# A change to a kernel

A Trainium2 kernel in raw Bass. Each change is traced through the code before it is run; then its result is given, and at the end why.

## The inputs

From the reference program:

~~~python
kernel_name = 'mk_adaln_ffn_d2_seqx_r4_a27a66'
~~~

The reference program's inputs, by name, type and shape:

~~~text
x: float32 [32, 64, 1024]
cond_128: float32 [32, 128]
fside_S_0: float32 [64]
L0_cond_weight: float32 [64, 16, 9]
L0_cond_c_weight: float32 [64, 128]
L0_ffn_w_up_codes: int32 [2818048]
L0_ffn_w_up_absmax: float32 [44032]
L0_ffn_b_up: float32 [2752]
L0_ffn_w_up_lora_a: float32 [1024, 16]
L0_ffn_w_up_lora_b: float32 [16, 2752]
L0_ffn_w_down_codes: int32 [2818048]
L0_ffn_w_down_absmax: float32 [44032]
L0_ffn_b_down: float32 [1024]
L0_ffn_w_down_lora_a: float32 [2752, 16]
L0_ffn_w_down_lora_b: float32 [16, 1024]
L1_cond_W0: float32 [128, 128]
L1_cond_b0: float32 [128]
L1_cond_W1: float32 [128, 128]
L1_cond_b1: float32 [128]
L1_cond_W2: float32 [128, 8]
L1_cond_b2: float32 [8]
L1_cond_weight: float32 [8, 64, 64, 1]
L1_cond_bias_k: float32 [8, 64]
L1_ffn_gate_w: float32 [8, 1024]
L1_ffn_gate_b: float32 [8]
L1_ffn_expert_w: float32 [8, 1024, 1024]
L1_ffn_expert_b: float32 [8, 1024]
~~~

## The kernel

This version passes the check below. Parts that the changes do not touch are left out, as marked.

~~~python
from contextlib import ExitStack
import concourse.bass as bass
import numpy as np
from concourse import mybir
F32 = mybir.dt.float32
F32R = mybir.dt.float32r
I32 = mybir.dt.int32
U32 = mybir.dt.uint32
ALU = mybir.AluOpType
ACT = mybir.ActivationFunctionType
AX = mybir.AxisListType
P = 128
B, CH, L = 32, 64, 1024
GROUPS, TAPS = 4, 9
GC = CH // GROUPS
J = P // GC
MB = L // J + 1
N = B * CH
HID = 2752
NT = -(-HID // P)
UNITS = NT // 2
CHUNK = 512
NC = N // CHUNK
CB = CHUNK // CH
JOBS = NC * UNITS
WT = 4 * UNITS
KT = L // P
R = 16
RS = 32
RK = 3 * RS
# ... lines 31 to 37 stand in the diff
SC = NS * ST // P
WIN = 4
# ... lines 40 to 58 left out
def wait(eng, sem, value):
    if isinstance(value, int) and value <= 0:
        return
    eng.wait_ge(sem, value)
# ... lines 63 to 68 left out
def program(nc, x_nat, x_conv, toep, cond_t, ctx_w_t, chan_bias, codes_up, codes_dn, am_up, am_dn, bias_up,
# ... lines 70 to 73 left out
    ctx = ExitStack()
    with ctx:
        def sem(name):
# ... lines 77 to 83 stand in the diff
        ident = sb(ctx, "ident", [P, P])
        ones = sb(ctx, "ones", [P, P])
        att_t = sb(ctx, "att_t", [E, B])
        logits = sb(ctx, "logits", [P, TILES, E])
        aggb = sb(ctx, "aggb", [P, TILES])
        gbs = sb(ctx, "gbs", [P, 1])
        pick = sb(ctx, "pick", [P, E])
# ... lines 91 to 133 stand in the diff
        z32 = sb(dyn, "z32", [P, 2, L])
        sb(dyn, "hidden_rest", [P, 2 * L])
        gts = sb(dyn, "gts", [P, KT, GQ])
        zt = sb(dyn, "zt", [P, L])
        bdg = sb(dyn, "bdg", [P, 2, P])
# ... lines 139 to 143 left out
        lora = sb(late, "lora", [RK, L], F32R)
        lora_t = sb(late, "lora_t", [RK, 2, P], F32R)
        lora_raw = sb(late, "lora_raw", [RK, P])
# ... lines 147 to 154 stand in the diff
        zth = sb(moe, "zth", [P, 2, KT, ST], F32R)
        ztl = sb(moe, "ztl", [P, 2, KT, ST], F32R)
        wraw = sb(moe, "wraw", [P, KT, L])
# ... lines 158 to 165 left out
        before = sb(moe, "before", [P, E, E])
# ... lines 167 to 187 left out
        xidx = sb(moe, "xidx", [P, 4], I32)
        moe.close()
# ... lines 190 to 202 stand in the diff
        lora_in, lora_split, lora_high_ready, lora_ready = (sem(n) for n in (
            "lora_in", "lora_split", "lora_high_ready", "lora_ready"))
        am_in = sem("am_in")
        head_ready, term_ready, term_added, scaled, ab_mm, w_ready, wh_ready, wl_ready = (sem(n) for n in (
            "head_ready", "term_ready", "term_added", "scaled", "ab_mm", "w_ready", "wh_ready", "wl_ready"))
        x1_in = [sem(f"x1_in{i}") for i in range(KT)]
        x1_used = sem("x1_used")
        up_mm, relu_done, hh_ready, hl_ready = sem("up_mm"), sem("relu_done"), sem("hh_ready"), sem("hl_ready")
        dn_mm, acc_added = sem("dn_mm"), sem("acc_added")
        bdg_in = [sem(f"bdg_in{i}") for i in range(2)]
# ... lines 213 to 226 left out
        xb_ready, y_ready = sem("xb_ready"), sem("y_ready")
        out_done = [sem(f"out_done{i}") for i in range(2)]
        act_passed, pool_passed, dve_passed = sem("act_passed"), sem("pool_passed"), sem("dve_passed")
        def whole(n):
            return wf[:, n // 4 % 2, n % 4]
        def high_part(n):
            return wh[:, 1 - n // 4 % 2, n % 4]
# ... lines 234 to 253 stand in the diff
                sp.dma_start(codes[:, n % 2], src[bass.ds(i * 4 + 2 * (n // 4) + n % 2, 1)].rearrange(
                    "a p n -> p (a n)")).then_inc(codes_in[n % 2], 16)
            def load_lora(i, n):
                wait(sp, lora_ready, i * 8 + n)
                src = lora_up_b if n % 4 < 2 else lora_dn_at
                sp.dma_start(lora_raw[:], src[bass.ds(i * 4 + 2 * (n // 4) + n % 2, 1)].rearrange(
                    "a r n -> (a r) n")).then_inc(lora_in, 16)
            def load_scales(i, n):
                t = i * 4 + 2 * (n // 4) + n % 2
                wait(sp, scaled, i * 8 + n)
                if n % 4 < 2:
                    sp.dma_start(am[:, 0:P].rearrange("p (o n) -> p o n", o=1), am_up[bass.ds(t, 1)].rearrange(
                        "a k (o n) -> (a k) o n", o=1).broadcast_to([16, 8, P])).then_inc(am_in, 16)
                else:
# ... lines 268 to 276 stand in the diff
                    else:
                        sp.wait_ge(up_mm, i * 8 + q)
                    sp.dma_start(ring[:, kt].rearrange("p s t -> p (s t)").bitcast(F32),
# ... lines 280 to 303 stand in the diff
                    if not isinstance(i, int) or i == 0 or k < 7:
                        load_codes(i, k + 5)
# ... lines 306 to 325 stand in the diff
                    wait(sp, wlr_ready, i * 16 + (8 * par + kt - 7))
                    sp.dma_start(wraw[:, kt], exp_w[bass.ds(e, 1), :, kt].rearrange("a p n -> p (a n)")).then_inc(wraw_in[kt], 16)
                wait(sp, xb_ready, i * 2 + (par - 1))
                sp.dma_start(ebs[:, par], exp_b[bass.ds(e, 1)].broadcast_to([P, L])).then_inc(eb_in[par], 16)
            sp.wait_ge(tiles_ready, 1)
# ... lines 331 to 335 left out
        def _(pool):
            last_row = pool.to_reg(N - 1)
            nc.gpsimd.memset(ident[:], 0.0).then_inc(ident_ready, 1)
            nc.gpsimd.memset(ones[:], 1.0).then_inc(ones_ready, 1)
# ... lines 340 to 367 stand in the diff
                    pool.dma_start(z_dram[bass.ds(i * 2 * P + k * P, P)], z32[:, k]).then_inc(z_stored[k], 16)
            pool.wait_ge(acc_added, TILES * UNITS)
# ... lines 370 to 407 left out
            def tile(i, s):
                left = NS if not isinstance(i, int) else NS - 2 * i - s
                if left > 3:
                    gather_z(i, s + 3)
                scatter(i, s)
                if left > 2:
                    gather_x(i, s + 2)
# ... lines 415 to 422 left out
            tile(NS // 2, 0)
            pool.wait_ge(out_done[0], 32 * (NS // 2 + 1))
# ... lines 425 to 443 stand in the diff
                    wait(act, dn_mm, i * 32 + 4 * (4 * unit + 4))
                look(whole(n), n, 0).then_inc(head_ready, 1)
            def ramps(i, n, terms):
                for m in terms:
                    e = NCH * n + m - 1
                    wait(act, term_added, i * (8 * NCH) + e - 1)
                    look(term[:, e % 2], n, m).then_inc(term_ready, 1)
            def lora_high(i, n):
                act.wait_ge(lora_in, i * 128 + 16 * (n + 1))
                wait(act, ab_mm, i * 8 + n - 1)
                nc.scalar.activation(lora_t[:, n % 2], lora_raw[:], ACT.Copy).then_inc(lora_high_ready, 1)
            def high(i, n):
                act.wait_ge(w_ready, i * 8 + n + 1)
                nc.scalar.activation(high_part(n), whole(n), ACT.Copy).then_inc(wh_ready, 1)
            def relu(i, q):
                act.wait_ge(up_mm, i * 8 + q + 1)
                act.sem_inc(act_passed, 1)
                for s in range(2):
                    nc.scalar.activation(bank[s], bank[s], ACT.Relu,
                                         bias=bup[:, bass.ds(i * 4 + 2 * (q // 4) + s, 1)]).then_inc(relu_done, 1)
                wait(act, dn_mm, i * 32 + 4 * (q - 1))
                act.wait_ge(relu_done, i * 16 + 2 * (q + 1))
# ... lines 466 to 518 stand in the diff
                relu(UNITS // 2, k + 1)
            act.wait_ge(aggb_ready, 2)
            def z_bias(i, p):
                act.wait_ge(z_mm, i * 2 + p + 1)
                wait(act, z_stored[p % 2], i * 16 + 16 * (p // 2))
                wait(act, z_tr, i * 2 + p - 1)
# ... lines 525 to 550 left out
                expert(i, 0, (i, 1))
                expert(i, 1, (i + 1, 0))
# ... lines 553 to 589 stand in the diff
                    dve.wait_ge(term_ready, i * (8 * NCH) + e + 1)
                    if m == 1:
# ... lines 592 to 605 left out
            def add_lora(i, n):
                dve.wait_ge(ab_mm, i * 8 + n + 1)
                dve.wait_ge(scaled, i * 8 + n + 1)
                nc.vector.tensor_tensor(whole(n), whole(n), pair[1][:], ALU.add).then_inc(w_ready, 1)
            def lora_low(i, n):
                dve.wait_ge(lora_high_ready, i * 8 + n + 1)
                nc.vector.tensor_tensor(lora_t[2 * RS:RK, n % 2], lora_raw[2 * RS:RK], lora_t[2 * RS:RK, n % 2],
                                        ALU.subtract).then_inc(lora_ready, 1)
            def low(i, n):
                dve.wait_ge(wh_ready, i * 8 + n + 1)
                nc.vector.tensor_tensor(low_part(n), whole(n), high_part(n), ALU.subtract).then_inc(wl_ready, 1)
            def hidden_low(i, q):
                dve.wait_ge(hh_ready, i * 8 + q + 1)
                h = 2 * (q % 2)
                nc.vector.tensor_tensor(hl[:, h:h + 2], pair[0][:].rearrange("p (s t) -> p s t", s=2), hh[:, h:h + 2],
                                        ALU.subtract).then_inc(hl_ready, 1)
            def add_down(i, q, j):
                dve.wait_ge(dn_mm, i * 32 + 4 * q + j + 1)
                if isinstance(i, int) and i == 0 and q < NC:
                    dve.wait_ge(acc_in[q], 16 * CT)
                else:
# ... lines 627 to 697 stand in the diff
                    scale(i, k + 4)
                    add_down(i, k, 2)
# ... lines 700 to 822 left out
        def _(pe):
            mm = nc.tensor.matmul
            def three(ps, ah, al, bh, bl, first, last):
                mm(ps, ah, bh, start=first, stop=False)
                mm(ps, ah, bl, start=False, stop=False)
# ... lines 828 to 864 stand in the diff
                wait(pe, w_ready, i * 8 + n)
                for h in range(2):
                    if n % 4 < 2:
                        for c in range(4):
                            ins = mm(bank[2 + h][:, c * P:(c + 1) * P], lora[:, (4 * h + c) * P:(4 * h + c + 1) * P],
                                     lora_t[:, n % 2], start=True, stop=True)
                    else:
                        ins = mm(bank[2 + h], lora_t[:, n % 2], lora[:, h * 512:(h + 1) * 512], start=True, stop=True)
                ins.then_inc(ab_mm, 1)
            def up(i, q, between=None):
# ... lines 875 to 889 stand in the diff
                    if kt == 3 and between:
                        lora_product(*between)
                return ins
            def down(i, q, between=None):
# ... lines 894 to 896 left out
                for j in range(CT):
                    wait(pe, acc_added, i * 32 + 4 * q + j - 1)
                    c = slice(j * P, (j + 1) * P)
                    for dh in range(2):
                        d = slice(dh * 512, (dh + 1) * 512)
                        for s in range(2):
                            n = 4 * (q // 4) + 2 + s
                            ins = three(bank[4 + 2 * (j % 2) + dh], hh[:, 2 * hp + s, c], hl[:, 2 * hp + s, c],
                                        high_part(n)[:, d], low_part(n)[:, d], s == 0, s == 1)
# ... lines 906 to 936 stand in the diff
                    ins = mm(bank[4 * (p % 2) + h], bdg[:, p % 2], rows, start=True, stop=True)
                ins.then_inc(z_mm, 1)
            def z_transposed(i, p):
                pe.wait_ge(z_ready, i * 2 + p + 1)
                wait(pe, zt_ready, i * 2 + p)
# ... lines 942 to 1007 left out
def layouts(x, cond_128, fside_S_0, L0_cond_weight, L0_cond_c_weight, L0_ffn_w_up_codes, L0_ffn_w_up_absmax,
# ... lines 1009 to 1017 left out
    x_conv = xp.reshape(B, GROUPS, GC, MB, J).transpose(2, 4, 0, 1, 3).reshape(P, B, GROUPS, MB)
    w = L0_cond_weight.reshape(GROUPS, GC, GC, TAPS)
    toep = np.zeros((GC, J, 2, GROUPS, J, GC), w.dtype)
# ... lines 1021 to 1030 left out
    kern = L1_cond_weight[..., 0]
    bias_up = padded(L0_ffn_b_up, 0, NT * P)
    bias_up[HID] = 1.0
    cd.reshape(NT * P, L)[HID] = len(NF4) - 1
    ad.reshape(2 * NT, L)[HID // 64] = L0_ffn_b_down
    lora_a = padded(L0_ffn_w_down_lora_a, 0, NT * P).reshape(NT, P, R).transpose(0, 2, 1)
# ... lines 1037 to 1050 stand in the diff
def kernel(**inputs):
    import concourse.bacc as bacc
    from concourse.bass_utils import run_bass_kernel_spmd
# ... lines 1054 to 1061 left out
~~~

## The check

Each version is built for the chip and then run in the instruction-level simulator with its race detector on. The run must end, and the outputs must be finite and agree with the reference within bounds. A version can fail by a data race, a semaphore race, a deadlock, NaN or inf, wrong values, a read of memory that it has not written, or a refusal by the build. The simulator fills memory that was never written with NaN and refuses most reads of bytes that still belong to an earlier tile.

## Change 1, to the kernel above

~~~diff
--- before.py
+++ after.py
@@ -31,7 +31,7 @@
 E = 8
 TILES = N // P
 CT = TILES // NC
-CONV_ORDER = (1, 2, 3, 0)
+HB = B // 2
 GQ = 32
 ST = 256
 NS = (N + E * (ST - 1)) // ST
@@ -77,7 +77,7 @@
             return ctx.enter_context(nc.semaphore(name))
         def sb(stack, name, shape, dt=F32):
             return stack.enter_context(nc.sbuf_tensor(name, shape, dt))
-        bd_dram = nc.dram_tensor("pair_kernels", (TILES, P, P), F32, kind="Internal").ap()
+        bd_dram = nc.dram_tensor("batch_kernels", (B, CH, CH), F32, kind="Internal").ap()
         x1_dram = nc.dram_tensor("x1_parts", (NC, KT, P, 2 * CHUNK), F32, kind="Internal").ap()
         z_dram = nc.dram_tensor("z_rows", (N, L), F32, kind="Internal").ap()
         x_dram = nc.dram_tensor("x_rows", (N, L), F32, kind="Internal").ap()
@@ -91,43 +91,46 @@
         late = ExitStack()
         conv = ExitStack()
         stage1 = sb(conv, "stage1", [P, KT, 2, CHUNK], F32R)
-        kerns = sb(conv, "kerns", [E, CH, P])
+        with ExitStack() as early:
+            kerns = sb(early, "kerns", [E, CH * CH])
+            aggs = sb(early, "aggs", [B, CH * CH])
+        stage2 = sb(conv, "stage2", [P, KT, 2, CHUNK], F32R)
         conv.close()
         acc = sb(late, "acc", [P, TILES, L])
-        cprod = sb(conv, "cprod", [P, B, CH])
         cwt = sb(conv, "cwt", [P, CH])
         cbias = sb(conv, "cbias", [1, CH])
         kernb = sb(conv, "kernb", [E, P])
-        ct = sb(conv, "ct", [P, B])
+        ct = sb(conv, "ct", [P, P])
         w0s = sb(conv, "w0s", [P, P])
         w1s = sb(conv, "w1s", [P, P])
         w2s = sb(conv, "w2s", [P, E])
         b0s = sb(conv, "b0s", [P, 1])
         b1s = sb(conv, "b1s", [P, 1])
         b2s = sb(conv, "b2s", [1, E])
-        lora_f = sb(conv, "lora_f", [RK, L])
         hid1 = sb(conv, "hid1", [P, B])
         hid2 = sb(conv, "hid2", [P, B])
         satt = sb(conv, "satt", [B, 3 * E])
+        mask = sb(conv, "mask", [P, B])
+        ctxp = sb(conv, "ctxp", [P, CH], F32R)
+        lora_f = sb(conv, "lora_f", [RK, L])
+        tz0 = sb(conv, "tz0", [P, 2, GROUPS, P])
+        ctxd0 = sb(conv, "ctxd0", [P, HB, CH], F32R)
+        early_xcv = [sb(conv, f"early_xcv{i}", [P, 2, GROUPS, MB]) for i in range(1, 4)]
         conv.close()
         ring = sb(late, "ring", [P, KT, 2, CHUNK], F32R)
         low = ExitStack()
         wl = sb(low, "wl", [P, 2, 4, L], F32R)
         low.close()
-        sb(conv, "even_up", [P, 2, L])
-        xcv1 = sb(conv, "xcv1", [P, 2, GROUPS, MB])
+        sb(conv, "even_whole", [P, 4, L])
+        stage0 = sb(conv, "stage0", [P, KT, 2, CHUNK], F32R)
         conv.close()
-        sb(conv, "even_whole", [P, 4, L])
-        stage2 = sb(conv, "stage2", [P, KT, 2, CHUNK], F32R)
-        sb(conv, "even_up_high", [P, 2, L])
-        bds = sb(conv, "bds", [P, TILES, P])
+        sb(conv, "even_whole_too", [P, 4, L])
+        tz1 = sb(conv, "tz1", [P, 2, GROUPS, P])
+        ctxd1 = sb(conv, "ctxd1", [P, HB, CH], F32R)
+        late_xcv = [sb(conv, f"late_xcv{i}", [P, 2, GROUPS, MB]) for i in range(1, 4)]
         conv.close()
         wf = sb(late, "wf", [P, 2, 4, L])
         wh = sb(late, "wh", [P, 2, 4, L], F32R)
-        tz = sb(conv, "tz", [P, 2, GROUPS, P])
-        ctxb = sb(conv, "ctxb", [P, N])
-        x32 = sb(conv, "x32", [P, 2, KT, CH])
-        conv.close()
         hh = sb(late, "hh", [P, 4, CHUNK], F32R)
         hl = sb(late, "hl", [P, 4, CHUNK], F32R)
         dyn = ExitStack()
@@ -147,8 +150,9 @@
         bup = sb(late, "bup", [P, NT])
         xcv0 = sb(late, "xcv0", [P, 2, GROUPS, MB])
         late.close()
-        xcv = (xcv0, xcv1)
-        stages = (ring, stage1, stage2, stage1)
+        xcv = ((xcv0, *early_xcv), (xcv0, *late_xcv))
+        tz, ctxd = (tz0, tz1), (ctxd0, ctxd1)
+        stages = (stage0, stage1, stage2, ring)
         moe = ExitStack()
         whr = sb(moe, "whr", [P, 4, L], F32R)
         wlr = sb(moe, "wlr", [P, 4, L], F32R)
@@ -190,13 +194,14 @@
         pair = [ctx.enter_context(nc.psum_tensor(f"pair{i}", [P, 1024], F32)) for i in range(4)]
         bank = [pair[i // 2][:, i % 2 * 512:(i % 2 + 1) * 512] for i in range(8)]
         ident_ready, ones_ready = sem("ident_ready"), sem("ones_ready")
-        mlp_const, conv_const, ffn_const = sem("mlp_const"), sem("conv_const"), sem("ffn_const")
+        mlp_const, ffn_const = sem("mlp_const"), sem("ffn_const")
         mlp_mm, mlp_act, mlp_dve, att_ready = sem("mlp_mm"), sem("mlp_act"), sem("mlp_dve"), sem("att_ready")
-        agg_mm, agg_ready, bds_zero, bds_stored = sem("agg_mm"), sem("agg_ready"), sem("bds_zero"), sem("bds_stored")
+        agg_mm, agg_ready, aggs_stored, bdg_zero = sem("agg_mm"), sem("agg_ready"), sem("aggs_stored"), sem("bdg_zero")
         aggb_mm, aggb_ready = sem("aggb_mm"), sem("aggb_ready")
-        cprod_ready, ctx_mm, ctxb_ready = sem("cprod_ready"), sem("ctx_mm"), sem("ctxb_ready")
-        xcv_in = [sem(f"xcv_in{i}") for i in range(2)]
-        conv_mm, x32_ready, x1h_ready, x1l_ready = sem("conv_mm"), sem("x32_ready"), sem("x1h_ready"), sem("x1l_ready")
+        ctx_const, ctx_mm, ctx_split, mask_ready, ctxd_ready, tz_in = (sem(n) for n in (
+            "ctx_const", "ctx_mm", "ctx_split", "mask_ready", "ctxd_ready", "tz_in"))
+        xcv_in = [sem(f"xcv_in{i}") for i in range(4)]
+        conv_mm, x1h_ready, x1l_ready = sem("conv_mm"), sem("x1h_ready"), sem("x1l_ready")
         x1_stored = [sem(f"x1_stored{i}") for i in range(NC)]
         acc_in = [sem(f"acc_in{i}") for i in range(NC)]
         codes_in = [sem(f"codes_in{i}") for i in range(2)]
@@ -234,20 +239,15 @@
         def low_part(n):
             return wl[:, n // 4 % 2, n % 4]
         block = ctx.enter_context(nc.Block())
-        MLP_CONSTS = 11
+        MLP_CONSTS = 10
         @block.sync
         def _(sp):
-            for dst, src in ((ct[:], cond_t), (w0s[:], w0), (b0s[:], b0), (w1s[:], w1), (b1s[:], b1), (w2s[:], w2),
-                             (b2s[:], b2), (kerns[:], kern), (kernb[:], kern_b), (pick[:], gate_pick), (gbs[:], gate_b)):
-                sp.dma_start(dst, src).then_inc(mlp_const, 16)
-            for dst, src in ((cwt[:], ctx_w_t), (cbias[:], chan_bias), (tz[:], toep)):
-                sp.dma_start(dst, src).then_inc(conv_const, 16)
-            for dst, src in ((lora_f[:], lora_tab), (bup[:], bias_up)):
-                sp.dma_start(dst, src).then_inc(ffn_const, 16)
+            for dst, src in ((ct[:], cond_t), (cwt[:], ctx_w_t), (cbias[:], chan_bias)):
+                sp.dma_start(dst, src).then_inc(ctx_const, 16)
+            sp.dma_start(tz0[:], toep).then_inc(tz_in, 16)
             def load_pair(p):
-                wait(sp, conv_mm, 2 * p - 2)
-                b = CB * CONV_ORDER[2 * p // CB] + 2 * p % CB
-                sp.dma_start(xcv[p % 2][:], x_conv[:, b:b + 2]).then_inc(xcv_in[p % 2], 16)
+                wait(sp, conv_mm, 2 * p - 6)
+                sp.dma_start(xcv[p // 8][p % 4][:], x_conv[:, 2 * p:2 * p + 2]).then_inc(xcv_in[p % 4], 16)
             def load_codes(i, n):
                 wait(sp, term_ready, i * (8 * NCH) + NCH * (n - 1))
                 src = codes_up if n % 4 < 2 else codes_dn
@@ -268,9 +268,9 @@
                     sp.dma_start(am[:], am_dn[bass.ds(t, 1)].rearrange("a k (o n) -> (a k) o n", o=1)
                                  .broadcast_to([2, 64, L])).then_inc(am_in, 16)
             def load_x1(i, q):
-                if isinstance(i, int) and i == 0 and q < NC:
-                    sp.wait_ge(x1_stored[q], 16 * KT)
-                    sp.wait_ge(x1_stored[0], 16 * KT)
+                if isinstance(i, int) and i == 0 and q < 2 * NC:
+                    sp.wait_ge(x1_stored[q % NC], 16 * KT)
+                    sp.wait_ge(x1_stored[NC - 1], 16 * KT)
                 for kt in range(KT):
                     if kt < KT - 1:
                         sp.wait_ge(x1_used, i * (8 * (KT - 1)) + (KT - 1) * (q - 1) + kt + 1)
@@ -280,24 +280,30 @@
                                  x1_dram[q % NC, kt]).then_inc(x1_in[kt], 16)
             load_pair(0)
             load_codes(0, 0)
+            load_pair(1)
             load_lora(0, 0)
-            load_pair(1)
             load_codes(0, 1)
             load_scales(0, 0)
-            for p in range(2, B // 2):
+            for p in range(2, 7):
                 load_pair(p)
-                if p == 5:
-                    load_lora(0, 1)
-                if p == 10:
-                    load_scales(0, 1)
-                    load_codes(0, 2)
-                    load_lora(0, 2)
+            load_lora(0, 1)
+            load_scales(0, 1)
+            load_codes(0, 2)
+            load_pair(7)
+            load_pair(8)
+            load_lora(0, 2)
+            load_codes(0, 3)
             load_scales(0, 2)
-            load_codes(0, 3)
+            sp.wait_ge(up_mm, 1)
+            sp.wait_ge(x1_stored[0], 16 * KT)
+            sp.dma_start(tz1[:], toep).then_inc(tz_in, 16)
+            for p in range(9, 12):
+                load_pair(p)
             load_lora(0, 3)
-            load_x1(0, 1)
+            load_codes(0, 4)
             load_scales(0, 3)
-            load_codes(0, 4)
+            for p in range(12, B // 2):
+                load_pair(p)
             load_lora(0, 4)
             for i in rounds(sp, UNITS // 2, last=True):
                 for k in range(8):
@@ -306,20 +312,21 @@
                     load_scales(i, k + 4)
                     if not isinstance(i, int) or i == 0 or k < 7:
                         load_lora(i, k + 5)
-                    load_x1(i, k + 2)
+                    if not isinstance(i, int) or i > 0 or k + 2 >= NC:
+                        load_x1(i, k + 2)
             load_x1(UNITS // 2, 2)
             load_x1(UNITS // 2, 3)
             for t in range(TILES):
                 sp.wait_ge(acc_added, TILES * (UNITS - 1) + t + 1)
                 sp.dma_start(x_dram[t * P:(t + 1) * P], acc[:, t]).then_inc(x_stored[t % 2], 16)
-            sp.wait_ge(scaled, WT)
-            sp.wait_ge(ab_mm, WT)
+            sp.wait_ge(bdg_zero, 1)
             sp.dma_start(gts[:], gate_t).then_inc(gts_in, 16)
             for i in rounds(sp, TILES // 2):
                 for k in range(2):
                     wait(sp, z_mm, i * 2 + k - 1)
-                    sp.dma_start(bdg[:, k], bd_dram[bass.ds(i * 2 + k, 1)].rearrange(
-                        "a p n -> p (a n)")).then_inc(bdg_in[k], 16)
+                    for c in range(2):
+                        sp.dma_start(bdg[c * CH:(c + 1) * CH, k, c * CH:(c + 1) * CH], bd_dram[bass.ds(
+                            i * 4 + 2 * k + c, 1)].rearrange("a p n -> p (a n)")).then_inc(bdg_in[k], 16)
             def load_expert(i, par):
                 e = sp.value_load(eti[0:1, bass.ds(i * 2 + par, 1)], min_val=0, max_val=E - 1)
                 for kt in range(KT):
@@ -340,28 +347,31 @@
             pool.wait_ge(ident_ready, 1)
             nc.gpsimd.affine_select(out=ident[:], in_=ident[:], compare_op=ALU.not_equal, fill=1.0, base=0,
                                     pattern=[[-1, P]], channel_multiplier=1).then_inc(ident_ready, 1)
-            nc.gpsimd.memset(bds[:], 0.0).then_inc(bds_zero, 1)
             def store_x1(c):
-                pool.wait_ge(x1l_ready, CB * (CONV_ORDER.index(c) + 1))
+                pool.wait_ge(x1l_ready, CB * (c + 1))
                 for kt in range(KT):
                     pool.dma_start(x1_dram[c, kt], stages[c][:, kt].rearrange("p s t -> p (s t)").bitcast(F32)
                                    ).then_inc(x1_stored[c], 16)
             def load_rows(c):
                 for t in range(CT * c, CT * (c + 1)):
                     pool.dma_start(acc[:, t], x_nat[t * P:(t + 1) * P]).then_inc(acc_in[c], 16)
+            store_x1(0)
             store_x1(1)
+            pool.wait_ge(agg_ready, 8)
+            pool.dma_start(bd_dram.rearrange("b i o -> b (i o)"), aggs[:]).then_inc(aggs_stored, 16)
             store_x1(2)
-            pool.wait_ge(agg_ready, 8)
-            pool.dma_start(bd_dram.rearrange("q p n -> p q n"), bds[:]).then_inc(bds_stored, 16)
-            store_x1(3)
-            store_x1(0)
-            pool.wait_ge(x1_stored[3], 16 * KT)
+            pool.wait_ge(up_mm, 2)
             pool.wait_ge(x1_stored[1], 16 * KT)
             load_rows(0)
             load_rows(1)
-            pool.wait_ge(agg_mm, 4)
+            store_x1(3)
+            pool.wait_ge(up_mm, 3)
+            pool.wait_ge(x1_stored[2], 16 * KT)
             load_rows(2)
             load_rows(3)
+            pool.wait_ge(scaled, WT)
+            pool.wait_ge(ab_mm, WT)
+            nc.gpsimd.memset(bdg[:], 0.0).then_inc(bdg_zero, 1)
             for i in rounds(pool, TILES // 2):
                 for k in range(2):
                     wait(pool, z_ready, i * 2 + k + 1)
@@ -425,19 +435,35 @@
             pool.wait_ge(out_done[1], 32 * (NS // 2))
         @block.scalar
         def _(act):
-            act.wait_ge(mlp_mm, 1)
-            nc.scalar.activation(hid1[:], bank[4][:, 0:B], ACT.Gelu, bias=b0s[:, 0:1]).then_inc(mlp_act, 1)
-            act.wait_ge(mlp_mm, 2)
-            nc.scalar.activation(hid2[:], bank[5][:, 0:B], ACT.Gelu, bias=b1s[:, 0:1]).then_inc(mlp_act, 1)
-            act.wait_ge(mlp_dve, 2)
-            nc.scalar.activation(satt[:, 0:E], bank[6][0:B, 0:E], ACT.Exp, bias=satt[:, 2 * E:2 * E + 1],
-                                 accum_out=satt[:, 2 * E + 1:2 * E + 2]).then_inc(mlp_act, 1)
+            for dst, src in ((lora_f[:], lora_tab), (bup[:], bias_up)):
+                act.dma_start(dst, src).then_inc(ffn_const, 16)
+            for dst, src in ((w0s[:], w0), (b0s[:], b0), (w1s[:], w1), (b1s[:], b1), (w2s[:], w2), (b2s[:], b2),
+                             (kerns[:], kern), (kernb[:], kern_b), (pick[:], gate_pick), (gbs[:], gate_b)):
+                act.dma_start(dst, src).then_inc(mlp_const, 16)
+            act.wait_ge(ctx_mm, 1)
+            nc.scalar.activation(ctxp[:], bank[3][:, 0:CH], ACT.Copy).then_inc(ctx_split, 1)
+            def perceptron(step):
+                if step == 0:
+                    act.wait_ge(mlp_mm, 1)
+                    nc.scalar.activation(hid1[:], bank[0][:, 0:B], ACT.Gelu, bias=b0s[:, 0:1]).then_inc(mlp_act, 1)
+                elif step == 1:
+                    act.wait_ge(mlp_mm, 2)
+                    nc.scalar.activation(hid2[:], bank[1][:, 0:B], ACT.Gelu, bias=b1s[:, 0:1]).then_inc(mlp_act, 1)
+                else:
+                    act.wait_ge(mlp_dve, 2)
+                    nc.scalar.activation(satt[:, 0:E], bank[2][0:B, 0:E], ACT.Exp, bias=satt[:, 2 * E:2 * E + 1],
+                                         accum_out=satt[:, 2 * E + 1:2 * E + 2]).then_inc(mlp_act, 1)
+            def aggregated(j):
+                act.wait_ge(agg_mm, j + 1)
+                nc.scalar.activation(aggs[:, j * 512:(j + 1) * 512], bank[j % 2][0:B], ACT.Copy).then_inc(agg_ready, 1)
             def look(out, n, m):
                 sign, scale, bend = TERMS[m]
                 return nc.scalar.activation(out, codes[:, n % 2], ACT.Relu, scale=scale, bias=-scale * bend)
             def head(i, n):
                 act.wait_ge(codes_in[n % 2], i * 64 + 16 * (n // 2 + 1))
                 unit = n // 4 - 2
+                if isinstance(i, int) and i == 0 and n == 4:
+                    act.wait_ge(conv_mm, B)
                 if n % 4 < 2:
                     wait(act, up_mm, i * 8 + 4 * unit + 4)
                 else:
@@ -466,53 +492,63 @@
                 h = 2 * (q % 2)
                 nc.scalar.activation(hh[:, h:h + 2], pair[0][:].rearrange("p (s t) -> p s t", s=2), ACT.Copy).then_inc(hh_ready, 1)
             def conv_high(k):
-                c, col = CONV_ORDER[k // CB], k % CB * CH
-                act.wait_ge(x32_ready, k + 1)
-                nc.scalar.activation(stages[c][:, :, 0, col:col + CH], x32[:, k % 2], ACT.Copy).then_inc(x1h_ready, 1)
+                c, col = k // CB, k % CB * CH
+                act.wait_ge(conv_mm, k + 1)
+                nc.scalar.activation(stages[c][:, :, 0, col:col + CH], bank[4 + k % 4].rearrange("p (j o) -> p j o", j=J),
+                                     ACT.Copy).then_inc(x1h_ready, 1)
             act.wait_ge(ffn_const, 32)
-            nc.scalar.activation(lora[:], lora_f[:], ACT.Copy).then_inc(lora_split, 1)
-            lora_high(0, 0)
-            for g in range(8):
-                if g == 3:
+            for k in range(HB):
+                conv_high(k)
+                if k < 3:
+                    perceptron(k)
+                if k == 0:
+                    head(0, 0)
+                    ramps(0, 0, (1,))
+                elif k < 7:
+                    ramps(0, 0, (k + 1,))
+                elif k == 7:
+                    head(0, 1)
+                elif k < 15:
+                    ramps(0, 1, (k - 7,))
+                if k == 3:
+                    nc.scalar.activation(lora[:], lora_f[:], ACT.Copy).then_inc(lora_split, 1)
+                    lora_high(0, 0)
+                if k == 9:
                     lora_high(0, 1)
-                if g == 6:
-                    lora_high(0, 2)
-                if CONV_ORDER[g // 2] == 3:
-                    act.wait_ge(x1_stored[1], 16 * KT)
-                n = g // 4
-                for k in range(4):
-                    conv_high(4 * g + k)
-                    if k == 1:
-                        if g % 4 == 0:
-                            head(0, n)
-                        else:
-                            ramps(0, n, (3 * (g % 4),) if g % 4 < 3 else ())
-                if g % 4 == 0:
-                    ramps(0, n, (1, 2))
-                elif g % 4 == 1:
-                    ramps(0, n, (4, 5))
-                elif g % 4 == 2:
-                    ramps(0, n, (7,))
-                else:
-                    high(0, n)
-            act.wait_ge(conv_mm, B)
-            act.wait_ge(bds_stored, 16)
-            lora_high(0, 3)
+                if k == 10:
+                    high(0, 0)
+                if k >= 8:
+                    aggregated(k - 8)
             head(0, 2)
-            ramps(0, 2, range(1, 7))
+            lora_high(0, 2)
+            ramps(0, 2, (1,))
+            high(0, 1)
+            ramps(0, 2, range(2, 8))
             relu(0, 0)
-            ramps(0, 2, (7,))
-            head(0, 3)
-            ramps(0, 3, (1,))
-            high(0, 2)
-            ramps(0, 3, range(2, 8))
+            act.wait_ge(aggs_stored, 16)
+            for k in range(HB, HB + CB):
+                conv_high(k)
+                if k == HB:
+                    head(0, 3)
+                    lora_high(0, 3)
+                if k < HB + 7:
+                    ramps(0, 3, (k - HB + 1,))
+                if k == HB + 1:
+                    high(0, 2)
+            high(0, 3)
+            relu(0, 1)
+            for k in range(HB + CB, B):
+                conv_high(k)
             for i in rounds(act, UNITS // 2):
                 for k in range(8):
-                    high(i, k + 3)
+                    early = isinstance(i, int) and k == 0
+                    if not early:
+                        high(i, k + 3)
                     lora_high(i, k + 4)
                     head(i, k + 4)
                     ramps(i, k + 4, range(1, 7))
-                    relu(i, k + 1)
+                    if not early:
+                        relu(i, k + 1)
                     ramps(i, k + 4, (7,))
             high(UNITS // 2, 3)
             for k in range(3):
@@ -553,37 +589,39 @@
             expert(NS // 2, 0, None)
         @block.vector
         def _(dve):
-            dve.wait_ge(mlp_mm, 3)
-            nc.vector.reduce_max(satt[:, 2 * E + 2:2 * E + 3], bank[6][0:B, 0:E], AX.X).then_inc(mlp_dve, 1)
-            dve.wait_ge(mlp_dve, 1)
-            nc.vector.tensor_scalar(satt[:, 2 * E:2 * E + 1], satt[:, 2 * E + 2:2 * E + 3], -1.0, None,
-                                    ALU.mult).then_inc(mlp_dve, 1)
-            dve.wait_ge(mlp_act, 3)
-            nc.vector.reciprocal(satt[:, 2 * E + 3:2 * E + 4], satt[:, 2 * E + 1:2 * E + 2]).then_inc(mlp_dve, 1)
-            dve.wait_ge(mlp_dve, 3)
-            nc.vector.tensor_scalar(satt[:, E:2 * E], satt[:, 0:E], satt[:, 2 * E + 3:2 * E + 4], None,
-                                    ALU.mult).then_inc(mlp_dve, 1)
-            dve.wait_ge(mlp_mm, 4)
-            nc.vector.tensor_copy(att_t[:], bank[7][0:E, 0:B]).then_inc(att_ready, 1)
-            dve.wait_ge(conv_const, 48)
-            cb = ct[:].rearrange("p (b o) -> p b o", o=1).broadcast_to([P, B, CH])
-            cw = cwt[:].rearrange("p (b o) -> p b o", b=1).broadcast_to([P, B, CH])
-            nc.vector.tensor_tensor(cprod[:], cb, cw, ALU.mult).then_inc(cprod_ready, 1)
-            for h in range(NC):
-                dve.wait_ge(ctx_mm, h + 1)
-                nc.vector.tensor_copy(ctxb[:, h * 512:(h + 1) * 512], bank[h]).then_inc(ctxb_ready, 1)
-            dve.wait_ge(ctxb_ready, NC)
-            dve.wait_ge(aggb_mm, 1)
-            for c in range(2):
-                rows = slice(64 * c, 64 * c + 64)
-                nc.vector.tensor_copy(aggb[rows, :], bank[6][rows, 0:B].rearrange("p (q c) -> p q c", c=2)[:, :, c]).then_inc(aggb_ready, 1)
-            def pair_kernels(i):
-                dve.wait_ge(agg_mm, i + 1)
-                dve.wait_ge(bds_zero, 1)
-                for c in range(2):
-                    rows = slice(64 * c, 64 * c + 64)
-                    src = bank[6 + i % 2][rows, :].rearrange("p (o q c) -> p q o c", q=TILES, c=2)[:, :, :, c]
-                    nc.vector.tensor_copy(bds[rows, :, 64 * c + 16 * i:64 * c + 16 * i + 16], src).then_inc(agg_ready, 1)
+            def perceptron(step):
+                if step == 0:
+                    dve.wait_ge(mlp_mm, 3)
+                    nc.vector.reduce_max(satt[:, 2 * E + 2:2 * E + 3], bank[2][0:B, 0:E], AX.X).then_inc(mlp_dve, 1)
+                    dve.wait_ge(mlp_dve, 1)
+                    nc.vector.tensor_scalar(satt[:, 2 * E:2 * E + 1], satt[:, 2 * E + 2:2 * E + 3], -1.0, None,
+                                            ALU.mult).then_inc(mlp_dve, 1)
+                elif step == 1:
+                    dve.wait_ge(mlp_act, 3)
+                    nc.vector.reciprocal(satt[:, 2 * E + 3:2 * E + 4], satt[:, 2 * E + 1:2 * E + 2]).then_inc(mlp_dve, 1)
+                    dve.wait_ge(mlp_dve, 3)
+                    nc.vector.tensor_scalar(satt[:, E:2 * E], satt[:, 0:E], satt[:, 2 * E + 3:2 * E + 4], None,
+                                            ALU.mult).then_inc(mlp_dve, 1)
+                elif step == 2:
+                    dve.wait_ge(mlp_mm, 4)
+                    nc.vector.tensor_copy(att_t[:], bank[0][0:E, 0:B]).then_inc(att_ready, 1)
+                else:
+                    dve.wait_ge(aggb_mm, 1)
+                    for c in range(2):
+                        rows = slice(64 * c, 64 * c + 64)
+                        nc.vector.tensor_copy(aggb[rows, :], bank[1][rows, 0:B].rearrange(
+                            "p (q c) -> p q c", c=2)[:, :, c]).then_inc(aggb_ready, 1)
+            dve.wait_ge(ident_ready, 2)
+            nc.vector.tensor_tensor(mask[:], ident[:, 0:B], ident[:, B:2 * B], ALU.add).then_inc(mask_ready, 1)
+            dve.wait_ge(ctx_split, 1)
+            nc.vector.tensor_tensor(ctxp[B:2 * B], bank[3][B:2 * B, 0:CH], ctxp[B:2 * B], ALU.subtract).then_inc(ctx_split, 1)
+            dve.wait_ge(ctx_split, 2)
+            dve.wait_ge(mask_ready, 1)
+            def context(h):
+                nc.vector.tensor_tensor(ctxd[h][:], ctxp[:].rearrange("p (b o) -> p b o", b=1).broadcast_to([P, HB, CH]),
+                                        mask[:, h * HB:(h + 1) * HB].rearrange("p (b o) -> p b o", o=1).broadcast_to([P, HB, CH]),
+                                        ALU.mult).then_inc(ctxd_ready, 1)
+            context(0)
             def add_ramps(i, n, terms):
                 for m in terms:
                     e = NCH * n + m - 1
@@ -627,71 +665,68 @@
                     dve.wait_ge(acc_added, i * 32 + 4 * (q - NC) + j + 1)
                 a = acc[:, CT * (q % NC) + j]
                 nc.vector.tensor_tensor(a, a, pair[2 + j % 2][:], ALU.add).then_inc(acc_added, 1)
-            def conv_sum(k):
-                dve.wait_ge(conv_mm, k + 1)
-                wait(dve, x1l_ready, k - 1)
-                col = (CB * CONV_ORDER[k // CB] + k % CB) * CH
-                cx = ctxb[:, col:col + CH].rearrange("p (j g o) -> p j g o", j=1, g=GROUPS)
-                nc.vector.tensor_tensor(x32[:, k % 2].rearrange("p j (g o) -> p j g o", g=GROUPS),
-                                        bank[4 + k % 2].rearrange("p (g j o) -> p j g o", g=GROUPS, j=J),
-                                        cx.broadcast_to([P, J, GROUPS, GC]), ALU.add).then_inc(x32_ready, 1)
             def conv_low(k):
-                c, col = CONV_ORDER[k // CB], k % CB * CH
+                c, col = k // CB, k % CB * CH
                 dve.wait_ge(x1h_ready, k + 1)
-                nc.vector.tensor_tensor(stages[c][:, :, 1, col:col + CH], x32[:, k % 2], stages[c][:, :, 0, col:col + CH],
-                                        ALU.subtract).then_inc(x1l_ready, 1)
-            dve.wait_ge(lora_split, 1)
-            nc.vector.tensor_tensor(lora[RS:2 * RS], lora_f[RS:2 * RS], lora[RS:2 * RS], ALU.subtract).then_inc(lora_split, 1)
-            lora_low(0, 0)
-            for g in range(8):
-                n = g // 4
-                if g == 3:
+                nc.vector.tensor_tensor(stages[c][:, :, 1, col:col + CH], bank[4 + k % 4].rearrange("p (j o) -> p j o", j=J),
+                                        stages[c][:, :, 0, col:col + CH], ALU.subtract).then_inc(x1l_ready, 1)
+            for k in range(HB):
+                conv_low(k)
+                if 2 <= k <= 5:
+                    perceptron(k - 2)
+                if k == 4:
+                    dve.wait_ge(lora_split, 1)
+                    nc.vector.tensor_tensor(lora[RS:2 * RS], lora_f[RS:2 * RS], lora[RS:2 * RS],
+                                            ALU.subtract).then_inc(lora_split, 1)
+                    lora_low(0, 0)
+                if 1 <= k < 8:
+                    add_ramps(0, 0, (k,))
+                elif k == 8:
+                    scale(0, 0)
+                elif k == 9:
+                    add_lora(0, 0)
+                elif k >= 10:
+                    add_ramps(0, 1, (k - 9,))
+                if k == 10:
                     lora_low(0, 1)
-                if g == 6:
-                    lora_low(0, 2)
-                for k in range(4):
-                    conv_sum(4 * g + k)
-                    if k:
-                        conv_low(4 * g + k - 1)
-                if g % 4 == 0:
-                    add_ramps(0, n, (1,))
-                    conv_low(4 * g + 3)
-                    add_ramps(0, n, (2,))
-                    if n:
-                        low(0, 0)
-                elif g % 4 == 1:
-                    add_ramps(0, n, (3,))
-                    conv_low(4 * g + 3)
-                    add_ramps(0, n, (4, 5))
-                elif g % 4 == 2:
-                    add_ramps(0, n, (6,))
-                    conv_low(4 * g + 3)
-                    add_ramps(0, n, (7,))
-                    scale(0, n)
-                else:
-                    conv_low(4 * g + 3)
-                    add_lora(0, n)
-                if 1 <= g <= 4:
-                    pair_kernels(g - 1)
+                elif k == 11:
+                    low(0, 0)
+            add_ramps(0, 1, (7,))
+            scale(0, 1)
+            add_lora(0, 1)
+            add_ramps(0, 2, (1,))
+            lora_low(0, 2)
             low(0, 1)
-            lora_low(0, 3)
-            add_ramps(0, 2, range(1, 7))
-            hidden_low(0, 0)
-            add_ramps(0, 2, (7,))
+            add_ramps(0, 2, range(2, 8))
             scale(0, 2)
             add_lora(0, 2)
-            add_ramps(0, 3, (1,))
-            low(0, 2)
-            add_ramps(0, 3, range(2, 8))
+            dve.wait_ge(up_mm, 1)
+            dve.wait_ge(x1_stored[0], 16 * KT)
+            context(1)
+            hidden_low(0, 0)
+            for k in range(HB, HB + CB):
+                conv_low(k)
+                if k < HB + 7:
+                    add_ramps(0, 3, (k - HB + 1,))
+                if k == HB + 1:
+                    lora_low(0, 3)
+                    low(0, 2)
             scale(0, 3)
             add_lora(0, 3)
+            low(0, 3)
+            hidden_low(0, 1)
+            for k in range(HB + CB, B):
+                conv_low(k)
             for i in rounds(dve, UNITS // 2):
                 for k in range(8):
+                    early = isinstance(i, int) and k == 0
                     add_ramps(i, k + 4, (1,))
-                    low(i, k + 3)
+                    if not early:
+                        low(i, k + 3)
                     lora_low(i, k + 4)
                     add_ramps(i, k + 4, range(2, 7))
-                    hidden_low(i, k + 1)
+                    if not early:
+                        hidden_low(i, k + 1)
                     add_down(i, k, 0)
                     add_ramps(i, k + 4, (7,))
                     add_down(i, k, 1)
@@ -828,37 +863,46 @@
                 return mm(ps, al, bh, start=False, stop=last)
             pe.wait_ge(ident_ready, 2)
             pe.wait_ge(ones_ready, 1)
-            pe.wait_ge(mlp_const, 16 * MLP_CONSTS)
-            mm(bank[4][:, 0:B], w0s[:], ct[:], start=True, stop=True).then_inc(mlp_mm, 1)
-            pe.wait_ge(mlp_act, 1)
-            mm(bank[5][:, 0:B], w1s[:], hid1[:], start=True, stop=True).then_inc(mlp_mm, 1)
-            pe.wait_ge(mlp_act, 2)
-            mm(bank[6][0:B, 0:E], hid2[:], w2s[:], start=True, stop=False)
-            mm(bank[6][0:B, 0:E], ones[0:1, 0:B], b2s[:], start=False, stop=True).then_inc(mlp_mm, 1)
-            pe.wait_ge(mlp_dve, 4)
-            nc.tensor.transpose(bank[7][0:E, 0:B], satt[:, E:2 * E], ident[0:B, 0:B]).then_inc(mlp_mm, 1)
-            pe.wait_ge(att_ready, 1)
-            mm(bank[6][:, 0:B], kernb[:], att_t[:], start=True, stop=True).then_inc(aggb_mm, 1)
-            pe.wait_ge(cprod_ready, 1)
-            for h in range(NC):
-                mm(bank[h], ones[:], cprod[:, h * CB:(h + 1) * CB], start=True, stop=False)
-                mm(bank[h], ones[0:1, :], cbias[:].rearrange("p (b o) -> p b o", b=1).broadcast_to([1, CB, CH]),
-                   start=False, stop=True).then_inc(ctx_mm, 1)
-            def aggregate(i):
-                if i == 0:
+            pe.wait_ge(ctx_const, 48)
+            mm(bank[3][:, 0:CH], ct[:], cwt[:], start=True, stop=False)
+            mm(bank[3][:, 0:CH], ones[0:1, :], cbias[:], start=False, stop=True).then_inc(ctx_mm, 1)
+            def perceptron(step):
+                if step == 0:
+                    pe.wait_ge(mlp_const, 16 * MLP_CONSTS)
+                    mm(bank[0][:, 0:B], w0s[:], ct[:, 0:B], start=True, stop=True).then_inc(mlp_mm, 1)
+                elif step == 1:
+                    pe.wait_ge(mlp_act, 1)
+                    mm(bank[1][:, 0:B], w1s[:], hid1[:], start=True, stop=True).then_inc(mlp_mm, 1)
+                elif step == 2:
+                    pe.wait_ge(mlp_act, 2)
+                    mm(bank[2][0:B, 0:E], hid2[:], w2s[:], start=True, stop=False)
+                    mm(bank[2][0:B, 0:E], ones[0:1, 0:B], b2s[:], start=False, stop=True).then_inc(mlp_mm, 1)
+                elif step == 3:
+                    pe.wait_ge(mlp_dve, 4)
+                    nc.tensor.transpose(bank[0][0:E, 0:B], satt[:, E:2 * E], ident[0:B, 0:B]).then_inc(mlp_mm, 1)
+                else:
+                    pe.wait_ge(att_ready, 1)
+                    mm(bank[1][:, 0:B], kernb[:], att_t[:], start=True, stop=True).then_inc(aggb_mm, 1)
+            def aggregate(j):
+                if j == 0:
                     pe.wait_ge(aggb_ready, 2)
-                wait(pe, agg_ready, 2 * (i - 1))
-                for o in range(16):
-                    ins = mm(bank[6 + i % 2][:, o * B:(o + 1) * B], kerns[:, 16 * i + o], att_t[:], start=True, stop=True)
-                ins.then_inc(agg_mm, 1)
+                wait(pe, agg_ready, j - 1)
+                mm(bank[j % 2][0:B], att_t[:], kerns[:, j * 512:(j + 1) * 512], start=True, stop=True).then_inc(agg_mm, 1)
             def conv(k):
+                h, p = k // HB, k // 2
                 if k % 2 == 0:
-                    pe.wait_ge(xcv_in[k // 2 % 2], 16 * (k // 4 + 1))
-                wait(pe, x32_ready, k - 1)
+                    pe.wait_ge(xcv_in[p % 4], 16 * (p // 4 + 1))
+                if k % HB == 0:
+                    pe.wait_ge(tz_in, 16 * (h + 1))
+                    pe.wait_ge(ctxd_ready, h + 1)
+                wait(pe, x1l_ready, k - 3)
+                whole_bank = bank[4 + k % 4].rearrange("p (j o) -> p j o", j=J)
+                mm(whole_bank, ones[:].bitcast(F32R), ctxd[h][:, k % HB:k % HB + 1].broadcast_to([P, J, CH]),
+                   start=True, stop=False)
                 for g in range(GROUPS):
                     for d in range(2):
-                        ins = mm(bank[4 + k % 2][:, g * P:(g + 1) * P], xcv[k // 2 % 2][:, k % 2, g, d:d + P], tz[:, d, g],
-                                 start=d == 0, stop=d == 1)
+                        ins = mm(whole_bank[:, :, g * GC:(g + 1) * GC], xcv[h][p % 4][:, k % 2, g, d:d + P], tz[h][:, d, g],
+                                 start=False, stop=g == GROUPS - 1 and d == 1)
                 ins.then_inc(conv_mm, 1)
             def lora_product(i, n):
                 pe.wait_ge(lora_ready, i * 8 + n + 1)
@@ -875,15 +919,17 @@
                 pe.wait_ge(wl_ready, i * 8 + 4 * (q // 4) + 2)
                 wait(pe, hl_ready, i * 8 + q)
                 for kt in range(KT):
-                    if isinstance(i, int) and i == q == 0:
+                    if isinstance(i, int) and i == 0 and q < NC:
+                        parts = stages[q]
                         if kt == 0:
-                            pe.wait_ge(x1l_ready, B)
+                            pe.wait_ge(x1l_ready, CB * (q + 1))
                     else:
-                        pe.wait_ge(x1_in[kt], i * 128 + 16 * q)
+                        parts = ring
+                        pe.wait_ge(x1_in[kt], i * 128 + 16 * (q - NC + 1))
                     for s in range(2):
                         c = slice(kt * P, (kt + 1) * P)
                         n = 4 * (q // 4) + s
-                        ins = three(bank[s], high_part(n)[:, c], low_part(n)[:, c], ring[:, kt, 0], ring[:, kt, 1],
+                        ins = three(bank[s], high_part(n)[:, c], low_part(n)[:, c], parts[:, kt, 0], parts[:, kt, 1],
                                     kt == 0, kt == KT - 1)
                     if kt < KT - 1:
                         ins.then_inc(x1_used, 1)
@@ -906,31 +952,36 @@
                     ins.then_inc(dn_mm, 1)
                     if j == 1 and between:
                         lora_product(*between)
-            for g in range(8):
-                for k in range(4):
-                    conv(4 * g + k)
-                if g == 0:
-                    pe.wait_ge(ctxb_ready, NC)
+            for k in range(HB):
+                conv(k)
+                if k < 5:
+                    perceptron(k)
+                elif k == 6:
                     pe.wait_ge(lora_split, 2)
                     lora_product(0, 0)
-                if 1 <= g <= 4:
-                    aggregate(g - 1)
-                if g == 4:
+                if k >= 8:
+                    aggregate(k - 8)
+                if k == 12:
                     lora_product(0, 1)
-            lora_product(0, 2)
-            up(0, 0).then_inc(up_mm, 1)
             pe.wait_ge(agg_ready, 8)
+            up(0, 0, (0, 2)).then_inc(up_mm, 1)
+            for k in range(HB, HB + CB):
+                conv(k)
+                if k == HB + 4:
+                    lora_product(0, 3)
             for i in rounds(pe, UNITS // 2):
                 for k in range(8):
-                    first = isinstance(i, int) and k == 0
-                    up(i, k + 1, (0, 3) if first else None).then_inc(up_mm, 1)
+                    up(i, k + 1).then_inc(up_mm, 1)
+                    if isinstance(i, int) and k == 0:
+                        for b in range(HB + CB, B):
+                            conv(b)
                     down(i, k, (i, k + 4))
             for k in range(NC):
                 if k < NC - 1:
                     up(UNITS // 2, k + 1).then_inc(up_mm, 1)
                 down(UNITS // 2, k)
             def z_product(i, p):
-                pe.wait_ge(bdg_in[p % 2], i * 16 + 16 * (p // 2 + 1))
+                pe.wait_ge(bdg_in[p % 2], i * 32 + 32 * (p // 2 + 1))
                 wait(pe, z_ready, i * 2 + p - 1)
                 for h in range(2):
                     rows = acc[:, bass.ds(i * 2 + p, 1), h * 512:(h + 1) * 512].rearrange("p a l -> p (a l)")
@@ -1037,14 +1088,14 @@
     lora_b = padded(L0_ffn_w_up_lora_b, 1, NT * P).reshape(R, NT, P).transpose(1, 0, 2)
     nothing = np.zeros_like(lora_a)
     return dict(
-        x_nat=x.reshape(N, L), x_conv=x_conv, toep=toep.reshape(P, 2, GROUPS, P), cond_t=cond_128.T,
+        x_nat=x.reshape(N, L), x_conv=x_conv, toep=toep.reshape(P, 2, GROUPS, P), cond_t=np.tile(cond_128.T, (1, P // B)),
         ctx_w_t=L0_cond_c_weight.T, chan_bias=fside_S_0.reshape(1, CH), codes_up=cu.reshape(NT, P, L), codes_dn=cd,
         am_up=au, am_dn=ad, bias_up=bias_up.reshape(NT, P).T,
         lora_tab=np.concatenate([L0_ffn_w_up_lora_a.reshape(P, J, R).transpose(2, 1, 0).reshape(R, L),
                                  L0_ffn_w_down_lora_b] * 3),
         lora_up_b=np.concatenate([lora_b, nothing] * 3, 1), lora_dn_at=np.concatenate([nothing, lora_a] * 3, 1), w0=L1_cond_W0, b0=L1_cond_b0.reshape(P, 1), w1=L1_cond_W1,
         b1=L1_cond_b1.reshape(P, 1), w2=L1_cond_W2, b2=L1_cond_b2.reshape(1, E),
-        kern=np.concatenate([kern, kern], 2), kern_b=np.concatenate([L1_cond_bias_k] * 2, 1),
+        kern=kern.transpose(0, 2, 1).reshape(E, CH * CH), kern_b=np.concatenate([L1_cond_bias_k] * 2, 1),
         gate_t=padded(L1_ffn_gate_w.T.reshape(KT, P, E).transpose(1, 0, 2), 2, GQ),
         gate_b=padded(L1_ffn_gate_b, 0, P).reshape(P, 1), gate_pick=np.tile(np.eye(GQ, E, dtype=np.float32), (P // GQ, 1)),
         exp_w=L1_ffn_expert_w.transpose(0, 2, 1).reshape(E, KT, P, L).transpose(0, 2, 1, 3), exp_b=L1_ffn_expert_b)
~~~

### Trace

1. Hunks in order.
- Constants: `CONV_ORDER` goes, `HB` = 16 arrives.
- DRAM `bd_dram` becomes [32,64,64].
- SBUF layout: `kerns`/`aggs` under `stage2`; `stage0` under the weights; `tz0/tz1`, `ctxd0/ctxd1` and seven `xcv` buffers; `stages = (stage0, stage1, stage2, ring)`.
- Semaphores: `ctx_*`, `mask_ready`, `tz_in`, `aggs_stored`, `bdg_zero`, four `xcv_in`.
- SP: new load order, `load_x1` from q = 4, `bdg` filled by two blocks.
- Pool: new stores, row loads and `bdg` memset.
- ACT and DVE: convolution work interleaved with the weights of n = 0 to 3; the perceptron in banks 0 to 2.
- PE: `conv` in banks 4 to 7 with the context folded in; convs 16–23 after `up(0,0)`, convs 24–31 after `up(0,1)`.
- Host layouts follow.

2. Layout. `wl` is closed before `wf` is allocated, so `wl` and `wf` share bytes and `low` works in place. `even_whole` covers `wf[0]` (16 KiB). `stage0` (32 KiB) covers `wf[1]` and `wh[0]`, while `high_part(0..3)` sits in `wh[1]`. `tz1` (4096 B), `ctxd1` (4096 B) and three late `xcv` (3 × 4128 B) total 20576 B, inside the region of `stage0`.
Can they land before `stage0` is finished with? SP has `wait_ge(up_mm, 1)` and `wait_ge(x1_stored[0], 16*KT)`; DVE has the same pair before `context(1)`. `head(0,4)`, the first write of `wf[1]`, waits `conv_mm >= 32`. Closed.

3. `stage2` over `kerns`/`aggs`: the first write is `conv_high(16)`, after `act.wait_ge(aggs_stored, 16)`; that store follows all eight aggregates. `acc` over `stage1` waits `up_mm >= 2` and `x1_stored[1]`; over `stage2`, `up_mm >= 3` and `x1_stored[2]`. `ring` is first written at `conv_high(24)`: conv 16 needed `ctxd_ready >= 2`, so `ctxp` and `mask` are spent; convs 0–15, the perceptron and `lora_split` precede it on PE. Nothing is left open there.

4. Input slots. `load_pair(p)` waits `conv_mm >= 2p-6`; p = 4 waits 2, so convs 0 and 1 have left slot 0. p = 15 waits 24, past convs 22 and 23 of pair 11. `conv` waits `xcv_in[p%4] >= 16*(p//4+1)`: pair 15 needs 64 on slot 3. Each slot's increments are ordered by that `conv_mm` wait.

5. Could the SP order hang? `load_scales(0,1)` needs `scaled` 1, from DVE after `conv_low(8)`, and pairs up to 6 are already issued. `load_lora(0,2)` needs `lora_ready` 2 from DVE at k = 10; conv 10 needs pair 5. `wait_ge(up_mm, 1)` needs `up(0,0)`, whose inner `lora_product(0,2)` needs `lora_ready` 3, and that comes before `context(1)` on DVE. `load_pair(11)` waits `conv_mm` 16, already met by convs 0–15. No cycle shows.

6. Context values. `ct` is tiled four times, so `bank[3]` repeats 32 rows. `ctxp[32:64]` becomes the residual of the F32R copy. `mask` selects partitions b and 32+b; the product with `ones` adds high and residual. In `conv` a 512-column matmul with `start=True` covers the whole bank, and the eight following matmuls use `start=False`, so one group accumulates as intended by the Trainium skill's PSUM page. `ones[:].bitcast(F32R)` reads 1.0, exact. The Trainium skill does not say whether a builder check covers that bitcast.

7. Banks 0 to 3. `aggregate(j)` uses bank j%2 after `agg_ready >= j-1`, and `pe.wait_ge(agg_ready, 8)` stands before `up(0,0)` writes banks 0 and 1. `bank[3]` is last read by DVE's residual, before `ctxd_ready`, which conv 0 waits on. `bank[2]` readers finish before perceptron step 4, ahead of `lora_product(0,0)` at k = 6. These hold.

8. Banks 4 to 7 between convs. Conv k writes bank 4+k%4 after `wait(pe, x1l_ready, k - 3)`. For k = 4 that is 1: `conv_low(0)` has read bank 4. For k = 31 it is 28: `conv_low(27)` has read bank 7. ACT reads each bank before DVE, joined by `x1h_ready`. Fine while another conv follows.

9. What follows conv 31? PE runs `up(0,1)`, convs 24–31, then `down(0,0,(0,4))`. `down` writes `bank[4 + 2*(j%2) + dh]`: j = 0 gives banks 4 and 5, j = 1 banks 6 and 7. Convs 28–31 left data there that `conv_high(28..31)` and `conv_low(28..31)` still have to read. Which wait holds `down` back?
`wait(pe, acc_added, 4*0 + j - 1)` is -1 at j = 0 and 0 at j = 1, both skipped. The last PE wait on `x1l_ready` was 28, in conv 31. `lora_product(0,4)` runs only after the j = 1 matmuls.

10. Lines 894 to 896 of `down` are left out and unchanged. The operands `down` needs are `hh`, `hl` and the parts of n = 2, 3. Their last DVE producers are `hidden_low(0,0)` (before `conv_low(16)`) and `low(0,3)` (before `conv_low(24)`); even `hidden_low(0,1)` precedes `conv_low(24)`. So waits on those operands leave convs 28–31 uncovered. Before the change, `up(0,0)` waited `x1l_ready >= B` and so protected every later `down`; the new line waits `CB * (q + 1)`: 8, then 16 for `up(0,1)`. On PE the full count of 32 is awaited only in `up(0,3)`, after `down(0,0)`. The lost wait has no printed replacement.

11. Overlap in time. With `x1l_ready` at 28, PE runs nine matmuls of conv 31 and moves straight to banks 4 and 5. ACT and DVE must still copy and subtract 512 columns each for convs 28 to 31; conv 31's own data cannot be read until conv 31 ends. The Trainium skill's PSUM page says a TensorE write and a ScalarE or VectorE access on one bank and quadrant raise a collision, and the hardware does not arbitrate. Bank 7 at j = 1 is equally unordered against `conv_low(31)`.

12. Remaining places. `load_x1(0,4)` waits `x1_used` 22 at kt = 0, counting four units of seven less six, so `ring` is read out by `up(0,3)` first. `bdg` has its memset after `scaled` and `ab_mm` reach WT, SP waits `bdg_zero`, and 32 per fill matches `z_product`. Both close.

13. Forecast: the build and early phase should go through; the unordered write of banks 4–7 by `down(0,0)` against the readers of convs 28–31 is the one fault found, and the race detector should report it before wrong values are compared. The remaining doubt is the three unseen lines in `down`.

Verdict before the run: it fails with a data race (chance of passing: 10 in 100).

### Result

The version failed with a data race.

~~~text
PsumBankConflict: PSUM bank conflict (core 0): PE WRITE(pair2) and the earlier Activation READ(pair2) both use PSUM bank 4, partitions 0-31, and nothing orders them: the earlier instruction is Activation instruction #100 and engine PE is only synchronized with Activation instructions through #99.
Prior Instruction I-1778 : ACT Activation wait:S[conv_mm]>=29 out=[dt.float32r@ring_set+256:[[8192, 128], [1024, 8], [1, 64]]] in=[dt.float32@pair2_set:[[1024, 128], [1, 512]], 0, 1, 0] func=ActivationFunctionType.Copy  update:S[x1h_ready]++1
Current Instruction I-4910 :  PE Matmult wait:S[hl_ready]>=1 out=[dt.float32@pair2_set:[[1024, 128], [1, 512]]] in=[dt.float32r@wh_set+6144:[[8192, 128], [1, 512]], dt.float32r@hh_set:[[2048, 128], [1, 128]]] start_tensor_calc=True stop_tensor_calc=False tile_size=(128, 128) tile_position=(0, 0) 
~~~

## Trying a fix

Step 9 found this. Activation I-1778, with `conv_mm` >= 29, is `conv_high(28)` reading bank 4; PE I-4910 is `down(0,0)` writing `pair2`. PE must await all 32 `x1l_ready` increments after `conv(31)`: each follows both readers, so one wait covers banks 4 to 7.

~~~diff
--- before.py
+++ after.py
@@ -976,4 +976,5 @@
                         for b in range(HB + CB, B):
                             conv(b)
+                        pe.wait_ge(x1l_ready, B)
                     down(i, k, (i, k + 4))
             for k in range(NC):
~~~

`conv_low(31)` follows `x1h_ready` 32, so a count of 32 puts both readers of all four banks before `down(0,0)`. The wait should not deadlock: ACT and DVE reach convs 24 to 31 after `up(0,1)` and `lora_product(0,3)`, both already issued, and need no `down`. It uses no space or new count. The remaining risk is a later fault hidden by this stop, in the row loads, the `bdg` fill or the output values. Chance of passing: 80 in 100.

The patched version passed the check.

The run confirms that the wait for `B` orders `down(0,0)` after the last convolution reads, with no deadlock and with outputs within bounds; the patched version was not run on a chip. The patch cures the fault. At j = 0, where banks 4 and 5 need a count of only 30, it gives up overlap with the last two `conv_low`. The printed lines show no second place.

## Why change 1 failed

The deciding rule is the Trainium skill's, on its PSUM page: two engines that touch one bank and quadrant must be ordered. Formerly `up(0,0)` waited `x1l_ready` >= `B`, which protected every later `down`; the change made it `CB * (q + 1)`. On a chip, by that page, overlapping accesses would raise a collision error and mostly give wrong reads. The matmul's `start=True` write can also replace a conv's data before it is read.

The trace in hindsight. The forecast was right. Steps 8 to 11 decided it, and they hold.

Step 10 argued past the left-out lines of `down` from how early its operands' producers come; the wait that the message prints on the matmul fits that. Step 6's doubt about `ones[:].bitcast(F32R)` is settled as far as the build and simulator go, since the patched version passed. The DVE reads and the bank 7 overlap of step 11 were not reported separately; they have the same cause, and the wait for 32 covers them.

To carry over. When a full-count wait is split into per-chunk waits and the producers are interleaved with other work, check which later accesses to the same buffers or PSUM banks relied on the full count, especially the first one after the last producer, where a lagged reuse wait leaves the final reads uncovered.
